# A change to a kernel

A Trainium2 kernel in raw Bass. Each change is traced through the code before it is run; then its result is given, and at the end why.

## The inputs

From the reference program:

~~~python
kernel_name = 'mk_adaln_d2_jaxref_r8_3ee3b4'
~~~

The reference program's inputs, by name, type and shape:

~~~text
L0_attn_x: float32 [1, 2048, 256]
L0_attn_Wq: float32 [256, 256]
L0_attn_bq: float32 [256]
L0_attn_Wk: float32 [256, 256]
L0_attn_bk: float32 [256]
L0_attn_Wv: float32 [256, 256]
L0_attn_bv: float32 [256]
L0_ffn_router_w: float32 [8, 256]
L0_ffn_gate_w: float32 [8, 256, 176]
L0_ffn_up_w: float32 [8, 256, 176]
L0_ffn_down_w: float32 [8, 176, 256]
L0_ffn_s_gate_w: float32 [256, 352]
L0_ffn_s_gate_b: float32 [352]
L0_ffn_s_up_w: float32 [256, 352]
L0_ffn_s_up_b: float32 [352]
L0_ffn_s_down_w: float32 [352, 256]
L0_ffn_s_down_b: float32 [256]
L0_c: float32 [1, 256]
L0_wmod: float32 [256, 1536]
L1_attn_A_l: float32 [32, 32]
L1_attn_r_l: float32 [1]
L1_attn_B_l: float32 [32, 32]
L1_attn_C_l: float32 [32, 32]
L1_ffn_weight: float32 [256, 256]
L1_ffn_bias: float32 [256]
L1_c: float32 [1, 256]
L1_wmod: float32 [256, 1536]
~~~

## The kernel

This version passes the check below. Parts that the changes do not touch are left out, as marked.

~~~python
import struct
from contextlib import ExitStack
import concourse.bass as bass
import numpy as np
from concourse import mybir
F32 = mybir.dt.float32
BF16 = mybir.dt.bfloat16
F32R = mybir.dt.float32r
ALU = mybir.AluOpType
ACT = mybir.ActivationFunctionType
AX = mybir.AxisListType
P = 128
T, D = 2048, 256
KT = D // P
NT = T // P
CH = 512
NC = T // CH
TPC = CH // P
H, DH = 16, 16
# ... lines 20 to 22 left out
MT = T // P
BLK = 6
KR = BLK * DH
NM = 3
Q_PART = (0, 0, 1, 0, 2, 1)
K_PART = (0, 1, 0, 2, 0, 1)
VW = 32
E, I, SI = 8, 176, 352
# ... lines 31 to 33 left out
LAST = IA - (NI - 1) * P
DX = 32
CR = 32
# ... lines 37 to 42 stand in the diff
    ctx = ExitStack()
    base = -(-nc.sbuf_base // 64) * 64
    top = [base]
    def region(nbytes):
        at = top[0]
# ... lines 48 to 50 left out
    def at(name, shape, dt, offset):
        return nc.alloc_sbuf_tensor_at(name, shape, dt, offset=offset)
    def new(name, shape, dt=F32):
        n = int(np.prod(shape[1:])) * (2 if dt == BF16 else 4)
        return at(name, shape, dt, region(n))
    with ctx:
# ... lines 57 to 61 left out
        bv_row = at("bv_row", [P, D], F32, wv_reg + KT * D * 4)
        sel = at("sel", [3 * CR, E * I], BF16, wv_reg)
        rows0 = new("rows0", [P, 4, D])
        GCA, GSA, GA, GB = range(4)
        mcol = [new(f"mcol{n}", [P, 12]) for n in range(2)]
        mv0, rs0 = new("mv0", [P, NT, 2]), new("rs0", [P, NT])
        mv1, rs1 = new("mv1", [P, TPC, 2]), new("rs1", [P, TPC])
# ... lines 69 to 74 stand in the diff
        mxp = new("mxp", [P, MI, 2])
        nmx = new("nmx", [P, MI])
        nm32, nmr = new("nm32", [MI, P]), new("nmr", [MI, P])
        nmp = new("nmp", [MI, NM, P], BF16)
        rec = new("rec", [P, TPC, G])
        rw = new("rw", [P, KT, E])
        rw_hi, rw_lo = new("rw_hi", [P, KT, E], F32R), new("rw_lo", [P, KT, E], F32R)
# ... lines 82 to 87 stand in the diff
        p_reg = region(2 * G * CH * 4)
        e_reg = region(8192)
        v_reg = region(MT * H * VW * 4)
        hT = at("hT", [P, KT, T], F32, hT_reg)
        kst = at("kst", [P, H, T], BF16, k_reg)
        qst = at("qst", [P, 4, G, CH], BF16, q_reg)
        xh = at("xh", [P, 2, TPC, D], F32, q_reg)
        q32 = at("q32", [P, 2, CH], F32, q_reg + 8192)
        res = at("res", [P, 2, CH], F32, q_reg + 8192 + 4096)
        qp = at("qp", [P, KT, 3, T], BF16, qp_reg)
        kp = at("kp", [P, KT, 3, T], BF16, p_reg)
# ... lines 99 to 101 left out
        att_u = at("att_u", [P, TPC, G, DH], F32, e_reg + 4096)
        xt = at("xt", [P, D], F32, e_reg + 5120)
        vp = at("vp", [P, MT, H, VW], F32, v_reg)
        wmod_sb = at("wmod_sb", [P, KT, 6 * D], F32, v_reg)
# ... lines 106 to 112 stand in the diff
        wg_raw = at("wg_raw", [P, KT, IA], F32, hT_reg)
        wg_hi, wg_lo = at("wg_hi", [P, KT, IA], F32R, qp_reg), at("wg_lo", [P, KT, IA], F32R, k0)
        wu_raw, wu_lo = at("wu_raw", [P, KT, IA], F32, k1), at("wu_lo", [P, KT, IA], F32R, k1)
        wd_raw, wd_lo = at("wd_raw", [P, NI, D], F32, k2), at("wd_lo", [P, NI, D], F32R, k2)
        wu_hi = at("wu_hi", [P, KT, IA], F32R, v_reg)
# ... lines 118 to 140 left out
        wmod1_sb = at("wmod1_sb", [P, KT, 6 * D], F32, p_reg)
# ... lines 142 to 157 left out
        ps = ctx.enter_context(nc.psum_tensor("ps", [P, 8, CH], F32))
        names = {}
        def sem(name):
# ... lines 161 to 175 stand in the diff
        mx_ps, mx_read, nmx_s = sem("mx_ps"), sem("mx_read"), sem("nmx_s")
        nmT_ps, nmT_s, nm_step, nm_s = sem("nmT_ps"), sem("nmT_s"), sem("nm_step"), sem("nm_s")
        sc_ps, p_s, pv_s, o_s, oT_ps, oT_s = sem("sc_ps"), sem("p_s"), sem("pv_s"), sem("o_s"), sem("oT_ps"), sem("oT_s")
        rec_s, att_step, att_s = sem("rec_s"), sem("att_step"), sem("att_s")
        res_step, res_s = sem("res_step"), sem("res_s")
        ffw_in = [sem(f"ffw_in{n}") for n in range(3)]
        l1_in, mod1_in = sem("l1_in"), sem("mod1_in")
        bn_go = sem("bn_go")
        wg_s, wu_hi_s, wu_s, wd_hi_s, wd_s = sem("wg_s"), sem("wu_hi_s"), sem("wu_s"), sem("wd_hi_s"), sem("wd_s")
        rw_s, wd2_s = sem("rw_s"), sem("wd2_s")
        h_hi_s, h_full_s, h_lo_s = sem("h_hi_s"), sem("h_full_s"), sem("h_lo_s")
        lg_ps, rt, ce_ps, ceT_s, sel_s = sem("lg_ps"), sem("rt"), sem("ce_ps"), sem("ceT_s"), sem("sel_s")
        lg_s, exp_s, ce_s = sem("lg_s"), sem("exp_s"), sem("ce_s")
        g_ps, u_ps, sig_s, t_s, cb_ps, full_s = (sem("g_ps"), sem("u_ps"), sem("sig_s"), sem("t_s"), sem("cb_ps"),
                                                 sem("full_s"))
        hid_hi_s, hid_lo_s, hid_used = sem("hid_hi_s"), sem("hid_lo_s"), sem("hid_used")
        y_read, y_s, xsd_s = sem("y_read"), sem("y_s"), sem("xsd_s")
        row_ps, row_s, rows1_s, gb1_s = sem("row_ps"), sem("row_s"), sem("rows1_s"), sem("gb1_s")
        ux_s, uw_ps, uw_s, s1_ps, relu_s, att_z = (sem("ux_s"), sem("uw_ps"), sem("uw_s"), sem("s1_ps"),
                                                   sem("relu_s"), sem("att_z"))
        hc_s, za_ps, za_read, za_s, xa_s = sem("hc_s"), sem("za_ps"), sem("za_read"), sem("za_s"), sem("xa_s")
        axa_ps, axa_s = sem("axa_ps"), sem("axa_s")
        bw_s, bwT_ps, bwT_s, f_ps, f_read, f_s = (sem("bw_s"), sem("bwT_ps"), sem("bwT_s"), sem("f_ps"),
                                                  sem("f_read"), sem("f_s"))
        res1_s, res1_step, xb_s, out_s = sem("res1_s"), sem("res1_step"), sem("xb_s"), sem("out_s")
        block = ctx.enter_context(nc.Block())
        kd = nc.dram_tensor("k_parts", (3, D, T), BF16, kind="Internal").ap()
        qd = nc.dram_tensor("q_parts", (3, D, T), BF16, kind="Internal").ap()
        x_v = x_in.rearrange("(t p) d -> p t d", p=P)
        out_v = out.rearrange("(t p) d -> p t d", p=P)
        def ln(n, c):
            return NC * n + c if n < 2 else NC * 2 + 2 * c + n - 2
# ... lines 208 to 210 left out
        def _(sp):
            for c in range(NC):
                sp.dma_start(x[:, TPC * c:TPC * (c + 1), :], x_v[:, TPC * c:TPC * (c + 1), :]).then_inc(x_in_s[c], 16)
            sp.dma_start(wk_sb[:], wk.rearrange("(k p) n -> p k n", p=P)).then_inc(wqk_in, 16)
# ... lines 215 to 220 stand in the diff
                             src[:, ft, :, cols]).then_inc(sem_, 16)
            def load_k(g, sem_):
                for b in range(BLK):
                    sp.dma_start(kst[DH * b:DH * (b + 1), G * g:G * (g + 1), :],
                                 kd[K_PART[b]].rearrange("(h d) n -> d h n", d=DH)[:, G * g:G * (g + 1), :]
                                 ).then_inc(sem_, 16)
            def load_q(g, c):
                for b in range(BLK):
                    sp.dma_start(qst[DH * b:DH * (b + 1), g, :, :],
                                 qd[Q_PART[b]].rearrange("(h d) n -> d h n", d=DH)[:, G * g:G * (g + 1), bass.ts(c, CH)]
                                 ).then_inc(q_in, 16)
            def store_max(slot):
                for m in range(NM):
                    sp.dma_start(qst[KR + m:KR + m + 1, slot, :, :].rearrange("p k (j n) -> p (k j) n", j=TPC),
                                 nmp[:, m, :]).then_inc(nm_in, 16)
            def load_gate_up(dst, experts, shared, sem_):
                for k in range(KT):
# ... lines 238 to 260 stand in the diff
            sp.wait_ge(nm_s, 1)
            store_max(0)
            sp.wait_ge(nm_in, 16 * NM)
            for v in range(2, G):
                load_q(v, 0)
                sp.wait_ge(q_in, 16 * BLK * (v + 1))
                sp.wait_ge(nm_s, v)
                store_max(v - 1)
                sp.wait_ge(nm_in, 16 * NM * v)
            for v in range(G, NU):
                c, g = v // NG, v % NG
                sp.wait_ge(sc_ps, G * MT * (v - NG + 1))
                load_q(g, c)
                sp.wait_ge(q_in, 16 * BLK * (v + 1))
                sp.wait_ge(nm_s, v)
                store_max((v - 1) % NG)
                sp.wait_ge(nm_in, 16 * NM * v)
# ... lines 278 to 281 left out
            sp.wait_ge(sc_ps, G * MT * (NU - 2))
            load_gate_up(wu_raw, up_w, su_w, ffw_in[1])
            sp.wait_ge(sc_ps, G * MT * (NU - 1))
# ... lines 285 to 287 left out
                         ).then_inc(ffw_in[2], 16)
            sp.dma_start(wd_raw[0:LAST, NI - 1, :], sd_w[(NI - 1 - IE) * P:SI, :]).then_inc(ffw_in[2], 16)
# ... lines 290 to 296 stand in the diff
            for c in range(NC):
                sp.wait_ge(f_s, 2 * (c + 1))
                sp.dma_start(out_v[:, TPC * c:TPC * (c + 1), :], x[:, TPC * c:TPC * (c + 1), :]).then_inc(out_s, 16)
# ... lines 300 to 307 stand in the diff
                last.then_inc(mcol_ps, 1)
            def mod_row(wmod_n, cb_n, j, bank):
                for k in range(KT):
                    last = nc.tensor.matmul(ps[:, bank, :], cb_n[:, k, :], wmod_n[:, k, CH * j:CH * (j + 1)],
                                            start=k == 0, stop=k == KT - 1)
                return last
            def transposes(n, c):
                q = ln(n, c)
                pe.wait_ge(xh_s, TPC * (q + 1))
                pe.wait_ge(hT_s, KT * q)
                for ft in range(KT):
                    for j in range(TPC):
# ... lines 320 to 364 stand in the diff
                hd, j = i // TPC, i % TPC
                for m in range(2):
                    col = CH * (2 * p + m)
                    last = nc.tensor.matmul(ps[:, 2 * p + m, :], qst[0:KR, g, hd, P * j:P * (j + 1)],
# ... lines 369 to 374 left out
            def unit(u, g, ahead, first=False, extra={}, banks=(4, 5, 6)):
                pe.wait_ge(nm_in, (u + 1) * (16 * NM))
                for t in range(MT):
# ... lines 378 to 381 left out
                    if run and i == 0:
                        pe.wait_ge(q_in, (u + 3) * (16 * BLK))
# ... lines 384 to 388 left out
                    for k in range(G):
# ... lines 390 to 402 left out
                        nc.tensor.matmul(ps[:, banks[k % len(banks)], :], kst[0:KR + NM, G * g + k, P * t:P * (t + 1)],
                                         qst[0:KR + NM, g, k, :], start=True, stop=True).then_inc(sc_ps, 1)
# ... lines 405 to 421 left out
            def weigh(g, t):
                for k in range(G):
                    last = nc.tensor.matmul(ps[VW * k:VW * (k + 1), 7, :], vp[:, t, G * g + k, :], prob[:, t % 2, k, :],
                                            start=t == 0, stop=t == MT - 1)
# ... lines 426 to 435 stand in the diff
            for i in range(LEAD):
                for p in range(2):
# ... lines 438 to 446 stand in the diff
                for g in range(1, NG + 1):
                    unit(c * NG + g, g % NG, 2)
            def turn(q, ft, bank):
# ... lines 450 to 452 left out
                last.then_inc(tr_ps, 1)
# ... lines 454 to 564 left out
                pe.wait_ge(lg_s, NC)
                turn_combine(NC - 1, 5)
# ... lines 567 to 578 stand in the diff
                return work
            chunk(0, {2: [lambda c: turn_combine(NC - 2, 5)], 5: [turn3(0)], 6: [turn3(1)], 7: [logits3], 8: [combine3], 9: [columns1],
                      10: [row1(0)], 11: [row1(1)], 12: [row1(2)]}, first=True)
# ... lines 582 to 658 left out
                for work in rest[it]:
                    work(NC)
# ... lines 661 to 668 stand in the diff
                     (AT_sb[:], AT), (BT_sb[:], BT), (CT_sb[:], CT), (r_col[:], r_l.unsqueeze(0).to_broadcast([P, 1]))]
            for dst, src in small:
                act.dma_start(dst, src, allow_slow_non_contiguous=True).then_inc(small_in, 16)
            act.wait_ge(bias0, 1)
            n_small = len(small)
            for b_sb, b in ((bg, sg_b), (bu, su_b)):
# ... lines 675 to 710 stand in the diff
                nc.scalar.activation(nm32[:], ps[0:MI, 2, 0:P], ACT.Copy).then_inc(nmT_s, 1)
            def leave_output(u):
                act.wait_ge(pv_s, (u + 1) * MT)
                nc.scalar.activation(o_sb[:], ps[:, 7, :], ACT.Copy).then_inc(o_s, 1)
            def leave_transposed(u):
# ... lines 716 to 720 left out
                nc.scalar.activation(o_tm[:].rearrange("p j k w -> p (j k w)"), ps[:, 0, :], ACT.Copy).then_inc(oT_s, 1)
# ... lines 722 to 724 left out
            def unit(u, first, ahead, extra={}, banks=(4, 5, 6)):
                for t in range(MT):
# ... lines 727 to 734 left out
                    for k in range(G):
                        act.wait_ge(sc_ps, u * (G * MT) + G * t + k + 1)
                        if k == 0 and not (first and t < 2):
                            act.wait_ge(pv_s, u * MT + t - 1)
                        nc.scalar.activation(prob[:, t % 2, k, :], ps[:, banks[k % len(banks)], :], ACT.Exp,
                                             scale=DH ** -0.5).then_inc(p_s, 1)
# ... lines 741 to 755 left out
            def chunk(c, slots, first=False):
                for it in range(NI):
# ... lines 758 to 762 left out
                    nc.scalar.activation(sig[0:rows, it % 2, :], ps[0:rows, it % 2, :], ACT.Silu,
                                         bias=bg[0:rows, it:it + 1]).then_inc(sig_s, 1)
# ... lines 765 to 773 left out
            def l1_modulate(n, ft):
                def work(c):
                    col = 0 if n == 2 else 6
                    act.wait_ge(tr_ps, KT * ln(n, c - 1) + ft + 1)
                    nc.scalar.activation(hTc[:, ft, :], ps[:, 5, :], ACT.Identity,
                                         scale=mcol[1][:, col + 2 + ft:col + 3 + ft],
                                         bias=mcol[1][:, col + ft:col + 1 + ft]).then_inc(hc_s, 1)
# ... lines 781 to 793 left out
        def _(dve):
            steps = [0]
            def then(ins):
                steps[0] += 1
                ins.then_inc(rows_step, 1)
                dve.wait_ge(rows_step, steps[0])
# ... lines 800 to 802 left out
            def statistics(n, c, complete=None):
                q = ln(n, c)
                mv = mv0[:, TPC * c:TPC * (c + 1), :] if n == 0 else mv1[:]
                if n >= 2:
                    dve.wait_ge(*complete)
                if n or c:
                    dve.wait_ge(var_s, TPC * q)
                if n >= 2:
                    dve.sem_inc(bn_go, 1)
                for j in range(TPC):
                    nc.vector.bn_stats(bn_st[:, j, :], x_cols(c * TPC + j)).then_inc(bn_s, 1)
                dve.wait_ge(bn_s, TPC * (q + 1))
                if n:
                    dve.wait_ge(xh_s, TPC * q)
                if n >= 2:
                    dve.sem_inc(bn_go, 1)
                for j in range(TPC):
                    nc.vector.bn_aggr(mv[:, j, :], bn_st[:, j, :]).then_inc(var_s, 1)
            def normalise(n, c):
                q = ln(n, c)
                dve.wait_ge(rs_s, q + 1)
                if n:
                    dve.wait_ge(tr_ps, KT * q)
                elif c >= 2:
                    dve.wait_ge(tr_ps, KT * (q - 1))
                for j in range(TPC):
                    t = TPC * c + j
                    mean, rs = (mv0[:, t, 0:1], rs0[:, t:t + 1]) if n == 0 else (mv1[:, j, 0:1], rs1[:, j:j + 1])
                    dst = xh[:, q % 2, j, :] if n == 0 else xh1[:, j, :]
                    nc.vector.tensor_scalar(dst, x_cols(t), mean, rs, ALU.subtract, ALU.mult).then_inc(xh_s, 1)
            def broadcast_c(n, cb_n):
# ... lines 834 to 845 stand in the diff
                then(nc.vector.tensor_scalar(dst, dst, 0.25, None, ALU.max))
                then(nc.vector.scalar_tensor_tensor(dst, tmp, -1.0, dst, ALU.add, ALU.mult))
            def modulation_rows(mr, rows):
                gate_row(rows[:, GA, :], mr[:, 2, :], rows[:, GCA, :])
# ... lines 850 to 900 stand in the diff
            def negative_max(v):
                dve.wait_ge(mx_read, (v + 1) * (2 * MI))
                dve.wait_ge(nmT_ps, v)
                nc.vector.tensor_reduce(nmx[:], mxp[:], AX.X, ALU.max, negate=True).then_inc(nmx_s, 1)
            def invert_sums(u):
                dve.wait_ge(oT_s, u + 1)
                nc.vector.reciprocal(rec[:], o_tm[:, :, :, DH]).then_inc(rec_s, 1)
# ... lines 908 to 934 left out
            def halves(c, ft, bank):
# ... lines 936 to 941 left out
                scale, shift = mcol[0][:, 8 + ft:9 + ft], mcol[0][:, 6 + ft:7 + ft]
# ... lines 943 to 950 left out
            def router(c, bank, col):
# ... lines 952 to 956 left out
                nc.vector.tensor_tensor(lg[:], ce[:], r4[:].unsqueeze(2).to_broadcast(all_e), ALU.subtract).then_inc(lg_s, 1)
# ... lines 958 to 976 left out
                rt_then(nc.vector.tensor_tensor(ce[:], ce[:], ce3[:, :, 0, 0:E], ALU.subtract))
                rt_then(nc.vector.tensor_copy(ce3[:, :, 1, 0:E], ce[:]))
                nc.vector.tensor_tensor(ce3[:, :, 2, 0:E], ce[:], ce3[:, :, 1, 0:E], ALU.subtract).then_inc(ce_s, 1)
            def combine_rows(c, bank):
# ... lines 981 to 986 stand in the diff
            def both_halves(c):
                for ft in range(KT):
                    halves(c, ft, 1)
            unit(NU - 2, False, 1, extra={11: [begin_feed], 12: [lambda: normalise(1, 0)]})
# ... lines 991 to 1005 left out
            nc.vector.tensor_tensor(wu_lo[:, :, early], wu_raw[:, :, early], wu_hi[:, :, early].bitcast(F32),
                                    ALU.subtract).then_inc(wu_s, 1)
            invert_sums(NU - 1)
            dve.wait_ge(wu_hi_s, 2)
            nc.vector.tensor_tensor(wu_lo[:, :, late], wu_raw[:, :, late], wu_hi[:, :, late].bitcast(F32),
                                    ALU.subtract).then_inc(wu_s, 1)
# ... lines 1012 to 1014 left out
            def chunk(c, slots, first=False):
                for it in range(NI):
# ... lines 1017 to 1030 left out
                    nc.vector.tensor_tensor(hid_lo[0:rows, it % 2, :], full, hid_hi[0:rows, it % 2, :].bitcast(F32),
                                            ALU.subtract).then_inc(hid_lo_s, 1)
                    for work in slots.get(it, ()):
                        work(c)
            def gate_sums(c):
                dve.wait_ge(hid_used, (c + 1) * NI)
                gb = rows0[:, GB, :].unsqueeze(1).to_broadcast([P, TPC, D])
                nc.vector.tensor_tensor(xh1[:], ps[:, 6:8, :].rearrange("p b (j d) -> p (b j) d", j=2), gb,
                                        ALU.mult).then_inc(y_read, 1)
            def row1(j):
                def work(c):
                    dve.wait_ge(row_ps, j + 1)
                    nc.vector.tensor_copy(mrow1[:, 2 * j:2 * j + 2, :].rearrange("p a d -> p (a d)"),
                                          ps[:, 5, :]).then_inc(row_s, 1)
                return work
            def rows_of_l1(c):
# ... lines 1047 to 1050 left out
                nc.vector.tensor_tensor(gb1[:], b1_row[:], rows1[:, GB, :], ALU.mult).then_inc(gb1_s, 1)
                nc.vector.tensor_scalar(rows1[:, RGA, :], rows1[:, GA, :], r_col[:, 0:1], None, ALU.mult).then_inc(rows1_s, 1)
            def complete3(c):
                dve.wait_ge(att_s, NU)
                statistics(1, NC - 1)
            chunk(0, {2: [lambda c: combine_rows(NC - 2, 5), lambda c: (dve.wait_ge(att_s, NU), broadcast_c(1, cb1))],
                      3: [complete3],
# ... lines 1058 to 1064 stand in the diff
                then(nc.vector.scalar_tensor_tensor(ux[:], mrow1[0:DX, 1, :], 1.0, xh1[0:DX, 0, :], ALU.add, ALU.mult))
                nc.vector.tensor_tensor(ux[:], ux[:], mrow1[0:DX, 0, :], ALU.add).then_inc(ux_s, 1)
            def leave_uw(c):
# ... lines 1068 to 1070 left out
            def add_product(c, half, ready, read, done, row):
                d = c - 1
                dve.wait_ge(ready, 2 * d + half + 1)
                nc.vector.tensor_tensor(yt2[:], ps[:, 5, :].rearrange("p (j d) -> p j d", j=2),
                                        rows1[:, row, :].unsqueeze(1).to_broadcast([P, 2, D]), ALU.mult).then_inc(read, 1)
                dve.wait_ge(read, 2 * d + half + 1)
                xs = x_cols(d * TPC + 2 * half, 2)
                nc.vector.tensor_tensor(xs, xs, yt2[:].rearrange("p j d -> p (j d)"), ALU.add).then_inc(done, 1)
# ... lines 1079 to 1103 left out
            def binarise(c):
# ... lines 1105 to 1107 left out
                for k in range(KT):
                    ins = nc.vector.tensor_scalar(bw[:, k, :], bw[:, k, :], -1.0, alpha[:, k:k + 1], ALU.add, ALU.mult)
# ... lines 1110 to 1138 left out
        def _(pool):
            setup = [0]
            def then(ins):
                setup[0] += 1
                ins.then_inc(res_step, 1)
                pool.wait_ge(res_step, setup[0])
            then(nc.gpsimd.memset(m05[:], -0.5))
            then(nc.gpsimd.memset(ident[:], 0.0))
            nc.gpsimd.affine_select(ident[:], ident[:], [[-1, P]], ALU.not_equal, 1.0, base=0,
# ... lines 1148 to 1155 stand in the diff
                mv, rs = (mv0, rs0) if n == 0 else (mv1, rs1)
                pool.wait_ge(var_s, TPC * (q + 1))
                nc.gpsimd.tensor_scalar(veps[:], mv[:, cols, 1], EPS, None, ALU.add).then_inc(veps_s, 1)
                pool.wait_ge(veps_s, q + 1)
                nc.gpsimd.tensor_tensor(rs[:, cols], veps[:], m05[:], ALU.pow).then_inc(rs_s, 1)
# ... lines 1161 to 1171 stand in the diff
                nc.gpsimd.tensor_copy(nmp[:, 0, :], nm32[:]).then_inc(nm_step, 1)
                pool.wait_ge(nm_step, v * 3 + 1)
                nc.gpsimd.tensor_tensor(nmr[:], nm32[:], nmp[:, 0, :], ALU.subtract).then_inc(nm_step, 1)
# ... lines 1175 to 1177 left out
                nc.gpsimd.tensor_tensor(nmp[:, 2, :], nmr[:], nmp[:, 1, :], ALU.subtract).then_inc(nm_s, 1)
# ... lines 1179 to 1185 left out
            def add_attention(u, c, g):
                pool.wait_ge(rec_s, u + 1)
                nc.gpsimd.tensor_tensor(att_u[:], o_tm[:, :, :, 0:DH], rec[:].unsqueeze(3).to_broadcast([P, TPC, G, DH]),
                                        ALU.mult).then_inc(att_step, 1)
# ... lines 1190 to 1192 left out
                nc.gpsimd.tensor_tensor(flat, flat, rows0[:, GA, w * g:w * (g + 1)].unsqueeze(1).to_broadcast([P, TPC, w]),
                                        ALU.mult).then_inc(att_step, 1)
# ... lines 1195 to 1278 left out
            for d in range(NC):
# ... lines 1280 to 1284 left out
                for j in range(TPC):
# ... lines 1286 to 1290 left out
                    ins = nc.gpsimd.tensor_tensor(x[:, t, :], x[:, t, :], xt1[:], ALU.add)
# ... lines 1292 to 1329 left out
~~~

## The check

Each version is built for the chip and then run in the instruction-level simulator with its race detector on. The run must end, and the outputs must be finite and agree with the reference within bounds. A version can fail by a data race, a semaphore race, a deadlock, NaN or inf, wrong values, a read of memory that it has not written, or a refusal by the build. The simulator fills memory that was never written with NaN and refuses most reads of bytes that still belong to an earlier tile.

## Change 1, to the kernel above

~~~diff
--- before.py
+++ after.py
@@ -37,6 +37,11 @@
 EARLY = 4
 EPS = 1e-5
 LEAD = 4
+PROJECTIONS = [("k", 0), ("k", 1), ("q", 0), ("k", 2), ("k", 3), ("q", 1), ("q", 2), ("q", 3)]
+ITEMS = [(which, c, ft) for which, c in PROJECTIONS for ft in range(KT)]
+EASY = 10
+FILL = [("v", 0), ("v", 1), ("i", 10), ("i", 11)] + [("v", i) for i in range(2, 8)] + [("i", n) for n in range(12, 16)]
+AHEAD = 2
 MI = G * TPC
 def build(nc, x_in, wq, bq, wk, bk, wv, bv, routerT, gate_w, up_w, down_w, sg_w, sg_b, su_w, su_b,
           sd_w, sd_b, c0, wmod0, AT, r_l, BT, CT, w1, b1, c1, wmod1, out):
@@ -69,6 +74,7 @@
         bn_st = new("bn_st", [P, TPC, 6])
         veps = new("veps", [P, TPC])
         m05 = new("m05", [P, TPC])
+        ones = new("ones", [P, P])
         c_col = [new(f"c_col{n}", [P, KT]) for n in range(2)]
         c_sil = [new(f"c_sil{n}", [P, KT]) for n in range(2)]
         bq_col, bk_col = new("bq_col", [P, KT]), new("bk_col", [P, KT])
@@ -82,6 +88,7 @@
         bg, bu = new("bg", [P, NI]), new("bu", [P, NI])
         AT_sb, BT_sb, CT_sb = new("AT_sb", [DX, DX]), new("BT_sb", [DX, DX]), new("CT_sb", [DX, DX])
         r_col = new("r_col", [P, 1])
+        wq_sb = new("wq_sb", [P, KT, D])
         k_reg = region(H * T * 2)
         q_reg = region(4 * G * CH * 2)
         qp_reg = region(KT * 3 * T * 2)
@@ -106,7 +113,6 @@
         mrow = at("mrow", [P, 6, D], F32, v_reg + 12288)
         cb = at("cb", [P, KT, P], F32, v_reg + 18432)
         wk_sb = at("wk_sb", [P, KT, D], F32, v_reg + 28672)
-        wq_sb = at("wq_sb", [P, KT, D], F32, v_reg + 30720)
         W_B = KT * IA * 4
         SPARE = H * T * 2 // 4
         k0, k1, k2, k3 = (k_reg + SPARE * g for g in range(4))
@@ -161,15 +167,17 @@
             names[name] = ctx.enter_context(nc.semaphore(name))
             return names[name]
         x_in_s = [sem(f"x_loaded{c}") for c in range(NC)]
+        c0_in, mod_a, r2_s, mrow_read, ones_s = (sem("c0_in"), sem("mod_a"), sem("r2_s"), sem("mrow_read"),
+                                                 sem("ones_s"))
         mod_in, wqk_in, wv_in, small_in = sem("mod_in"), sem("wqk_in"), sem("wv_in"), sem("small_in")
         consts, bias0 = sem("consts"), sem("bias0")
         c_ready, cb_ready, mcol_ps, mrow_ps = sem("c_ready"), sem("cb_ready"), sem("mcol_ps"), sem("mrow_ps")
         mcol_ready, mrow_ready, rows_step = sem("mcol_ready"), sem("mrow_ready"), sem("rows_step")
         bn_s, var_s, veps_s, rs_s, xh_s = sem("bn_s"), sem("var_s"), sem("veps_s"), sem("rs_s"), sem("xh_s")
         tr_ps, hT_s = sem("tr_ps"), sem("hT_s")
-        proj_ps, q32_s, hi_s, r_s, mid_s, split_s = (sem("proj_ps"), sem("q32_s"), sem("hi_s"), sem("r_s"),
+        proj_ps, q32_s, r_s, mid_s, split_s = (sem("proj_ps"), sem("q32_s"), sem("r_s"),
                                                      sem("mid_s"), sem("split_s"))
-        v_ps, v_s, vconst = sem("v_ps"), sem("v_s"), sem("vconst")
+        v_ps, v_s, vb_s, vconst = sem("v_ps"), sem("v_s"), sem("vb_s"), sem("vconst")
         kst_in = [sem(f"kst_in{g}") for g in range(3)]
         kd_out, qd_out = sem("kd_out"), sem("qd_out")
         kst_one, q_in, nm_in = sem("kst_one"), sem("q_in"), sem("nm_in")
@@ -215,6 +223,10 @@
             sp.dma_start(wq_sb[:], wq.rearrange("(k p) n -> p k n", p=P)).then_inc(wqk_in, 16)
             sp.dma_start(wv_sb[:], wv.rearrange("(k p) n -> p k n", p=P)).then_inc(wv_in, 16)
             sp.dma_start(bv_row[:], bv.unsqueeze(0).to_broadcast([P, D])).then_inc(wv_in, 16)
+            sp.wait_ge(ones_s, 1)
+            for m in range(NM):
+                sp.dma_start(kst[KR + m:KR + m + 1].rearrange("p h t -> p (h t)").rearrange("p (a b) -> p a b", a=P)[:, :, :],
+                             ones[:].bitcast(BF16)).then_inc(kst_one, 16)
             def store_parts(src, dst, ft, c, sem_):
                 cols = slice(CH * c, CH * (c + 1))
                 sp.dma_start(dst[:, P * ft:P * (ft + 1), cols].rearrange("a p n -> p a n"),
@@ -238,23 +250,24 @@
                     sp.dma_start(dst[:, :, 0:E * I].rearrange("p k (e i) -> p k e i", e=E)[:, k],
                                  experts.rearrange("e (k p) i -> k p e i", p=P)[k]).then_inc(sem_, 16)
                 sp.dma_start(dst[:, :, E * I:IA], shared.rearrange("(k p) i -> p k i", p=P)).then_inc(sem_, 16)
-            for c in range(NC):
-                for ft in range(KT):
-                    sp.wait_ge(split_s, KT * c + ft + 1)
-                    store_parts(kp, kd, ft, c, kd_out)
+            def store_items(lo, hi):
+                for n in range(lo, hi):
+                    which, c, ft = ITEMS[n]
+                    sp.wait_ge(split_s, n + 1)
+                    if which == "k":
+                        store_parts(kp, kd, ft, c, kd_out)
+                    else:
+                        store_parts(qp, qd, ft, c, qd_out)
+            store_items(0, EASY)
+            sp.wait_ge(qd_out, 16 * KT)
+            load_q(0, 0)
             sp.wait_ge(kd_out, 16 * KT * NC)
             load_k(0, kst_in[0])
-            for c in range(NC):
-                for ft in range(KT):
-                    sp.wait_ge(split_s, KT * NC + KT * c + ft + 1)
-                    store_parts(qp, qd, ft, c, qd_out)
-                if c == 0:
-                    sp.wait_ge(qd_out, 16 * KT)
-                    load_q(0, 0)
-                    load_k(1, kst_in[1])
-                    sp.wait_ge(q_in, 16 * BLK)
-                    load_q(1, 0)
-                    sp.wait_ge(q_in, 16 * BLK * 2)
+            load_k(1, kst_in[1])
+            sp.wait_ge(q_in, 16 * BLK)
+            load_q(1, 0)
+            sp.wait_ge(q_in, 16 * BLK * 2)
+            store_items(EASY, len(ITEMS))
             load_k(2, kst_in[2])
             load_k(3, kst_in[2])
             sp.wait_ge(qd_out, 16 * KT * NC)
@@ -290,7 +303,7 @@
             sp.wait_ge(pv_s, MT * NU)
             sp.dma_start(wmod1_sb[:], wmod1.rearrange("(k p) n -> p k n", p=P)).then_inc(mod1_in, 16)
             sp.wait_ge(row_ps, 3)
-            sp.wait_ge(mcol_ps, 2)
+            sp.wait_ge(mcol_ps, 3)
             sp.dma_start(sdb_row[:], sd_b.unsqueeze(0).to_broadcast([P, D])).then_inc(l1_in, 16)
             sp.dma_start(b1_row[:], b1.unsqueeze(0).to_broadcast([P, D])).then_inc(l1_in, 16)
             sp.dma_start(w1_sb[:], w1.rearrange("(k p) n -> p k n", p=P)).then_inc(l1_in, 16)
@@ -300,8 +313,8 @@
             sp.wait_ge(out_s, 16 * NC)
         @block.tensor
         def _(pe):
-            def mod_columns(n, wmod_n, bank):
-                for j in range(12):
+            def mod_columns(n, wmod_n, bank, cols):
+                for j in cols:
                     for k in range(KT):
                         last = nc.tensor.matmul(ps[:, bank, j:j + 1], wmod_n[:, k, P * j:P * (j + 1)],
                                                 c_sil[n][:, k:k + 1], start=k == 0, stop=k == KT - 1)
@@ -320,45 +333,58 @@
                         last = nc.tensor.transpose(ps[:, ft, P * j:P * (j + 1)],
                                                    xh[:, q % 2, j, P * ft:P * (ft + 1)], ident[:])
                     last.then_inc(tr_ps, 1)
-            def project(i, w, c, ft):
+            def project(n):
+                which, c, ft = ITEMS[n]
+                w = wk_sb if which == "k" else wq_sb
                 pe.wait_ge(hT_s, KT * (c + 1))
-                if i >= 2:
-                    pe.wait_ge(q32_s, i - 1)
+                if n >= 2:
+                    pe.wait_ge(q32_s, n - 1)
                 for k in range(KT):
-                    last = nc.tensor.matmul(ps[:, 2 + i % 2, :], w[:, k, P * ft:P * (ft + 1)],
+                    last = nc.tensor.matmul(ps[:, 4 + n % 2, :], w[:, k, P * ft:P * (ft + 1)],
                                             hT[:, k, CH * c:CH * (c + 1)], start=k == 0, stop=k == KT - 1)
                 last.then_inc(proj_ps, 1)
-            pe.wait_ge(mod_in, 32)
-            pe.wait_ge(c_ready, 1)
-            pe.wait_ge(cb_ready, 1)
-            mod_columns(0, wmod_sb, 7)
-            for j in range(3):
-                last = mod_row(wmod_sb, cb, j, 4 + j)
-            last.then_inc(mrow_ps, 1)
-            pe.wait_ge(consts, 1)
-            transposes(0, 0)
-            pe.wait_ge(wqk_in, 32)
-            for c in range(1, NC):
-                transposes(0, c)
-                for ft in range(KT):
-                    project(KT * (c - 1) + ft, wk_sb, c - 1, ft)
-            for ft in range(KT):
-                project(KT * (NC - 1) + ft, wk_sb, NC - 1, ft)
-            for c in range(NC):
-                for ft in range(KT):
-                    project(KT * NC + KT * c + ft, wq_sb, c, ft)
-            pe.wait_ge(wv_in, 32)
-            for i in range(MT // 2):
-                if i < 2:
-                    pe.wait_ge(mrow_ready, 1)
-                else:
+            def project_v(i):
+                if i >= 2:
                     pe.wait_ge(v_s, i - 1)
                 for j in range(2):
                     for k in range(KT):
-                        last = nc.tensor.matmul(ps[:, 4 + i % 2, D * j:D * (j + 1)],
+                        last = nc.tensor.matmul(ps[:, 6 + i % 2, D * j:D * (j + 1)],
                                                 hT[:, k, P * (2 * i + j):P * (2 * i + j + 1)], wv_sb[:, k, :],
                                                 start=k == 0, stop=k == KT - 1)
                 last.then_inc(v_ps, 1)
+            def fill(i):
+                which, n = FILL[i]
+                if which == "v":
+                    project_v(n)
+                else:
+                    project(n)
+            pe.wait_ge(consts, 1)
+            transposes(0, 0)
+            pe.wait_ge(mod_a, 16)
+            pe.wait_ge(c_ready, 1)
+            mod_columns(0, wmod_sb, 7, range(4))
+            transposes(0, 1)
+            pe.wait_ge(wqk_in, 32)
+            project(0)
+            project(1)
+            transposes(0, 2)
+            for n in range(2, 6):
+                project(n)
+            transposes(0, 3)
+            for n in range(6, EASY):
+                project(n)
+            pe.wait_ge(mod_in, 32)
+            pe.wait_ge(cb_ready, 1)
+            pe.wait_ge(hT_s, KT * NC)
+            for j in range(3):
+                last = mod_row(wmod_sb, cb, j, j)
+            last.then_inc(mrow_ps, 1)
+            pe.wait_ge(mcol_ready, 1)
+            mod_columns(0, wmod_sb, 7, range(6, 10))
+            pe.wait_ge(wv_in, 32)
+            pe.wait_ge(mcol_ready, 2)
+            for i in range(AHEAD):
+                fill(i)
             def maxima(g, i, p, n):
                 if not isinstance(n, int) or n >= 2:
                     pe.wait_ge(mx_read, n - 1)
@@ -426,10 +452,12 @@
                 last.then_inc(pv_s, 1)
             pe.wait_ge(kst_in[0], 16 * BLK)
             pe.wait_ge(q_in, 16 * BLK)
-            pe.wait_ge(q32_s, 2 * KT * NC)
+            pe.wait_ge(mrow_read, 1)
             for i in range(MI):
                 for p in range(2):
                     maxima(0, i, p, 2 * i + p)
+                if i + AHEAD < len(FILL):
+                    fill(i + AHEAD)
             max_row(0, 2 * MI)
             pe.wait_ge(kst_in[1], 16 * BLK)
             pe.wait_ge(q_in, 16 * BLK * 2)
@@ -438,9 +466,10 @@
                     if i == 0 and p == 1:
                         pe.wait_ge(nmT_s, 1)
                     maxima(1, i, p, 2 * MI + 2 * i + p)
-            pe.wait_ge(v_s, MT // 2)
+            pe.wait_ge(vb_s, MT // 2)
             pe.wait_ge(vconst, 1)
-            pe.wait_ge(kst_one, 1)
+            pe.wait_ge(kst_one, 16 * NM)
+            pe.wait_ge(q32_s, len(ITEMS))
             pe.wait_ge(kst_in[2], 32 * BLK)
             unit(0, 0, 2, first=True)
             with pe.Fori(0, NC - 1) as c:
@@ -567,12 +596,12 @@
             def columns1(c):
                 pe.wait_ge(ceT_s, NC)
                 pe.wait_ge(mod1_in, 16)
-                mod_columns(1, wmod1_sb, 5)
+                mod_columns(1, wmod1_sb, 5, (0, 1, 2, 3, 6, 7, 8, 9))
             def row1(j):
                 def work(c):
                     if j == 0:
                         pe.wait_ge(cb_ready, 2)
-                        pe.wait_ge(mcol_ready, 2)
+                        pe.wait_ge(mcol_ready, 3)
                     else:
                         pe.wait_ge(row_s, j)
                     mod_row(wmod1_sb, cb1, j, 5).then_inc(row_ps, 1)
@@ -661,8 +690,13 @@
             l1_feed(1)(NC)
         @block.scalar
         def _(act):
-            act.dma_start(c_col[0][:], c0.rearrange("o (k p) -> p (o k)", p=P), allow_slow_non_contiguous=True).then_inc(mod_in, 16)
-            act.dma_start(wmod_sb[:], wmod0.rearrange("(k p) n -> p k n", p=P)).then_inc(mod_in, 16)
+            act.dma_start(c_col[0][:], c0.rearrange("o (k p) -> p (o k)", p=P), allow_slow_non_contiguous=True).then_inc(c0_in, 16)
+            wmod_v = wmod0.rearrange("(k p) n -> p k n", p=P)
+            for j in range(3):
+                cols = slice(CH * j, CH * (j + 1))
+                act.dma_start(wmod_sb[:, :, cols], wmod_v[:, :, cols]).then_inc(mod_in if j else mod_a, 16)
+            act.wait_ge(c0_in, 16)
+            nc.scalar.activation(c_sil[0][:], c_col[0][:], ACT.Silu).then_inc(c_ready, 1)
             small = [(bk_col[:], bk.rearrange("(k p) -> p k", p=P)), (bq_col[:], bq.rearrange("(k p) -> p k", p=P)),
                      (c_col[1][:], c1.rearrange("o (k p) -> p (o k)", p=P)),
                      (rw[:], routerT.rearrange("(k p) e -> p k e", p=P)),
@@ -675,36 +709,38 @@
                 act.dma_start(b_sb[:, IE:NI - 1], b[0:(NI - 1 - IE) * P].rearrange("(t p) -> p t", p=P),
                               allow_slow_non_contiguous=True).then_inc(small_in, 16)
                 act.dma_start(b_sb[0:LAST, NI - 1:NI], b[(NI - 1 - IE) * P:SI].unsqueeze(1)).then_inc(small_in, 16)
-            act.wait_ge(mod_in, 32)
             act.wait_ge(small_in, 16 * (n_small + 4))
-            for n in range(2):
-                last = nc.scalar.activation(c_sil[n][:], c_col[n][:], ACT.Silu)
-            last.then_inc(c_ready, 1)
-            act.wait_ge(consts, 1)
-            def modulate(n, c):
-                q = ln(n, c)
-                for ft in range(KT):
-                    act.wait_ge(tr_ps, KT * q + ft + 1)
-                    nc.scalar.activation(hT[:, ft, CH * c:CH * (c + 1)], ps[:, ft, :], ACT.Identity,
-                                         scale=mcol[0][:, 2 + ft:3 + ft],
-                                         bias=mcol[0][:, ft:1 + ft]).then_inc(hT_s, 1)
-            def proj(i, b_col, ft):
-                act.wait_ge(proj_ps, i + 1)
-                if i >= 2:
-                    act.wait_ge(split_s, i - 1)
-                nc.scalar.activation(q32[:, i % 2, :], ps[:, 2 + i % 2, :], ACT.Identity,
-                                     bias=b_col[:, ft:ft + 1]).then_inc(q32_s, 1)
-            act.wait_ge(mcol_ready, 1)
-            modulate(0, 0)
-            for c in range(1, NC):
-                modulate(0, c)
-                for ft in range(KT):
-                    proj(KT * (c - 1) + ft, bk_col, ft)
-            for ft in range(KT):
-                proj(KT * (NC - 1) + ft, bk_col, ft)
-            for c in range(NC):
-                for ft in range(KT):
-                    proj(KT * NC + KT * c + ft, bq_col, ft)
+            nc.scalar.activation(c_sil[1][:], c_col[1][:], ACT.Silu).then_inc(c_ready, 1)
+            def parts_of(n):
+                which, c, ft = ITEMS[n]
+                return (kp if which == "k" else qp)[:, ft, :, CH * c:CH * (c + 1)]
+            def middle(n):
+                if n < EASY:
+                    act.wait_ge(r_s, n + 1)
+                else:
+                    act.wait_ge(r2_s, n - EASY + 1)
+                nc.scalar.activation(parts_of(n)[:, 1], res[:, n % 2, :], ACT.Copy).then_inc(mid_s, 1)
+            def item(n):
+                which, c, ft = ITEMS[n]
+                bias = (bk_col if which == "k" else bq_col)[:, ft:ft + 1]
+                act.wait_ge(proj_ps, n + 1)
+                nc.scalar.activation(parts_of(n)[:, 0], ps[:, 4 + n % 2, :], ACT.Identity, bias=bias)
+                nc.scalar.activation(q32[:, n % 2, :], ps[:, 4 + n % 2, :], ACT.Identity, bias=bias).then_inc(q32_s, 1)
+            for n in range(EASY):
+                item(n)
+                if n:
+                    middle(n - 1)
+            middle(EASY - 1)
+            act.wait_ge(mrow_ready, 1)
+            for which, n in FILL:
+                if which == "v":
+                    act.wait_ge(v_ps, n + 1)
+                    nc.scalar.activation(vp[:, 2 * n:2 * n + 2, :, 0:DH].rearrange("p j h d -> p (j h) d"),
+                                         ps[:, 6 + n % 2, :].rearrange("p (j h d) -> p (j h) d", j=2, h=H),
+                                         ACT.Copy).then_inc(v_s, 1)
+                else:
+                    item(n)
+                    middle(n)
             def max_rows(v):
                 act.wait_ge(nmT_ps, v + 1)
                 act.wait_ge(nm_s, v)
@@ -834,12 +870,18 @@
                 for k in range(KT):
                     last = nc.vector.tensor_copy(cb_n[:, k, :], c_sil[n][:, k:k + 1].to_broadcast([P, P]))
                 last.then_inc(cb_ready, 1)
-            def columns(n, bank):
-                dve.wait_ge(mcol_ps, n + 1)
-                then(nc.vector.tensor_copy(mcol[n][:], ps[:, bank, 0:12]))
+            def columns(n, bank, lo, hi, ready):
+                dve.wait_ge(mcol_ps, ready)
+                then(nc.vector.tensor_copy(mcol[n][:, lo:hi], ps[:, bank, lo:hi]))
                 for a in (2, 8):
-                    last = nc.vector.tensor_scalar(mcol[n][:, a:a + 2], mcol[n][:, a:a + 2], 1.0, None, ALU.add)
+                    if lo <= a < hi:
+                        last = nc.vector.tensor_scalar(mcol[n][:, a:a + 2], mcol[n][:, a:a + 2], 1.0, None, ALU.add)
                 last.then_inc(mcol_ready, 1)
+            def modulate(c):
+                for ft in range(KT):
+                    dve.wait_ge(tr_ps, KT * c + ft + 1)
+                    nc.vector.tensor_scalar(hT[:, ft, CH * c:CH * (c + 1)], ps[:, ft, :], mcol[0][:, 2 + ft:3 + ft],
+                                            mcol[0][:, ft:1 + ft], ALU.mult, ALU.add).then_inc(hT_s, 1)
             def gate_row(dst, src, tmp):
                 then(nc.vector.tensor_scalar(tmp, src, 0.0, 2.0, ALU.is_ge, ALU.mult))
                 then(nc.vector.scalar_tensor_tensor(dst, src, -1.0, src, ALU.mult, ALU.max))
@@ -850,51 +892,44 @@
                 gate_row(rows[:, GB, :], mr[:, 5, :], rows[:, GCA, :])
                 then(nc.vector.scalar_tensor_tensor(rows[:, GCA, :], mr[:, 1, :], 1.0, rows[:, GA, :], ALU.add, ALU.mult))
                 return nc.vector.tensor_tensor(rows[:, GSA, :], mr[:, 0, :], rows[:, GA, :], ALU.mult)
-            def split(i, parts, ft, c):
-                b, cols = i % 2, slice(CH * c, CH * (c + 1))
-                dve.wait_ge(q32_s, i + 1)
-                nc.vector.tensor_copy(parts[:, ft, 0, cols], q32[:, b, :]).then_inc(hi_s, 1)
-                dve.wait_ge(hi_s, i + 1)
-                nc.vector.tensor_tensor(res[:, b, :], q32[:, b, :], parts[:, ft, 0, cols], ALU.subtract).then_inc(r_s, 1)
-                dve.wait_ge(r_s, i + 1)
-                nc.vector.tensor_copy(parts[:, ft, 1, cols], res[:, b, :]).then_inc(mid_s, 1)
-                dve.wait_ge(mid_s, i + 1)
-                nc.vector.tensor_tensor(parts[:, ft, 2, cols], res[:, b, :], parts[:, ft, 1, cols],
-                                        ALU.subtract).then_inc(split_s, 1)
-            dve.wait_ge(x_in_s[0], 16)
-            statistics(0, 0)
-            dve.wait_ge(c_ready, 1)
-            broadcast_c(0, cb)
-            columns(0, 7)
-            normalise(0, 0)
-            dve.wait_ge(x_in_s[1], 16)
-            statistics(0, 1)
-            normalise(0, 1)
-            dve.wait_ge(mrow_ps, 1)
-            for j in range(3):
-                ins = nc.vector.tensor_copy(mrow[:, 2 * j:2 * j + 2, :].rearrange("p a d -> p (a d)"), ps[:, 4 + j, :])
-            then(ins)
-            modulation_rows(mrow, rows0).then_inc(mrow_ready, 1)
-            for c in range(2, NC):
+            def residue(n):
+                which, c, ft = ITEMS[n]
+                dve.wait_ge(q32_s, n + 1)
+                if n >= 2:
+                    dve.wait_ge(split_s, n - 1)
+                hi = (kp if which == "k" else qp)[:, ft, 0, CH * c:CH * (c + 1)]
+                nc.vector.tensor_tensor(res[:, n % 2, :], q32[:, n % 2, :], hi, ALU.subtract).then_inc(r_s, 1)
+            for c in range(2):
                 dve.wait_ge(x_in_s[c], 16)
                 statistics(0, c)
                 normalise(0, c)
-                for ft in range(KT):
-                    split(KT * (c - 2) + ft, kp, ft, c - 2)
-            for c in range(2, NC):
-                for ft in range(KT):
-                    split(KT * c + ft, kp, ft, c)
-            for c in range(NC):
-                for ft in range(KT):
-                    split(KT * NC + KT * c + ft, qp, ft, c)
-            dve.wait_ge(wv_in, 32)
-            dve.wait_ge(vconst, 1)
-            for i in range(MT // 2):
-                dve.wait_ge(v_ps, i + 1)
-                nc.vector.tensor_tensor(vp[:, 2 * i:2 * i + 2, :, 0:DH],
-                                        ps[:, 4 + i % 2, :].rearrange("p (j h d) -> p j h d", j=2, h=H),
-                                        bv_row[:].rearrange("p (h d) -> p h d", h=H).unsqueeze(1).to_broadcast([P, 2, H, DH]),
-                                        ALU.add).then_inc(v_s, 1)
+            dve.wait_ge(c_ready, 1)
+            broadcast_c(0, cb)
+            columns(0, 7, 0, 4, 1)
+            dve.wait_ge(mcol_ready, 1)
+            modulate(0)
+            dve.wait_ge(x_in_s[2], 16)
+            statistics(0, 2)
+            normalise(0, 2)
+            modulate(1)
+            dve.wait_ge(x_in_s[3], 16)
+            statistics(0, 3)
+            normalise(0, 3)
+            residue(0)
+            residue(1)
+            modulate(2)
+            for n in range(2, 6):
+                residue(n)
+            modulate(3)
+            for n in range(6, EASY):
+                residue(n)
+            dve.wait_ge(mrow_ps, 1)
+            for j in range(3):
+                ins = nc.vector.tensor_copy(mrow[:, 2 * j:2 * j + 2, :].rearrange("p a d -> p (a d)"), ps[:, j, :])
+            ins.then_inc(mrow_read, 1)
+            dve.wait_ge(mrow_read, 1)
+            columns(0, 7, 6, 10, 2)
+            modulation_rows(mrow, rows0).then_inc(mrow_ready, 1)
             def reduce_pair(i, p, n):
                 dve.wait_ge(mx_ps, n + 1)
                 nc.vector.tensor_reduce(mxp[:, i, p:p + 1], ps[:, 2 * p:2 * p + 2, :], AX.XY, ALU.max).then_inc(mx_read, 1)
@@ -981,6 +1016,7 @@
                 dve.wait_ge(ce_ps, c + 1)
                 nc.vector.tensor_copy(ceT[:, CH * c:CH * (c + 1)], ps[0:3 * CR, bank, :]).then_inc(ceT_s, 1)
             def begin_feed():
+                dve.wait_ge(mcol_ready, 2)
                 dve.wait_ge(qd_out, 16 * KT * NC)
                 dve.wait_ge(att_s, NG * (NC - 1))
                 statistics(1, 0)
@@ -1058,7 +1094,7 @@
                       4: [lambda c: normalise(1, NC - 1)],
                       5: [lambda c: halves(NC - 1, 0, 5)], 6: [lambda c: halves(NC - 1, 1, 5)],
                       7: [lambda c: router(NC - 1, 5, 0)], 8: [lambda c: combine_rows(NC - 1, 5)],
-                      9: [lambda c: columns(1, 5)], 10: [row1(0)], 11: [row1(1)], 12: [row1(2)], 13: [rows_of_l1]},
+                      9: [lambda c: columns(1, 5, 0, 10, 3)], 10: [row1(0)], 11: [row1(1)], 12: [row1(2)], 13: [rows_of_l1]},
                   first=True)
             def first_tokens(c):
                 dve.wait_ge(xh_s, TPC * (ln(2, 0) + 1))
@@ -1148,8 +1184,7 @@
                                     channel_multiplier=1).then_inc(consts, 1)
             pool.wait_ge(consts, 1)
             one_pair = struct.unpack("<f", struct.pack("<I", 0x3F803F80))[0]
-            nc.gpsimd.memset(kst[KR:KR + NM].rearrange("p h t -> p (h t)").bitcast(F32), one_pair).then_inc(kst_one, 1)
-            pool.wait_ge(kst_one, 1)
+            nc.gpsimd.memset(ones[:], one_pair).then_inc(ones_s, 1)
             def deviation(n, c):
                 q = ln(n, c)
                 cols = slice(TPC * c, TPC * (c + 1)) if n == 0 else slice(0, TPC)
@@ -1161,11 +1196,34 @@
                 pool.wait_ge(rs_s, q + 1)
             for c in range(NC):
                 deviation(0, c)
-            pool.wait_ge(proj_ps, 2 * KT * NC)
+            def residue(n):
+                which, c, ft = ITEMS[n]
+                pool.wait_ge(q32_s, n + 1)
+                pool.wait_ge(split_s, n - 1)
+                hi = (kp if which == "k" else qp)[:, ft, 0, CH * c:CH * (c + 1)]
+                nc.gpsimd.tensor_tensor(res[:, n % 2, :], q32[:, n % 2, :], hi, ALU.subtract).then_inc(r2_s, 1)
+            def last_part(n):
+                which, c, ft = ITEMS[n]
+                pool.wait_ge(mid_s, n + 1)
+                parts = (kp if which == "k" else qp)[:, ft, :, CH * c:CH * (c + 1)]
+                nc.gpsimd.tensor_tensor(parts[:, 2], res[:, n % 2, :], parts[:, 1], ALU.subtract).then_inc(split_s, 1)
+            for n in range(EASY):
+                last_part(n)
+            pool.wait_ge(proj_ps, EASY)
             pool.wait_ge(mrow_ready, 1)
             nc.gpsimd.memset(vp[:, :, :, DH + 1:VW], 0.0)
             nc.gpsimd.memset(vp[:, :, :, DH], 1.0).then_inc(vconst, 1)
             pool.wait_ge(vconst, 1)
+            pool.wait_ge(wv_in, 32)
+            for which, n in FILL:
+                if which == "v":
+                    pool.wait_ge(v_s, n + 1)
+                    v_n = vp[:, 2 * n:2 * n + 2, :, 0:DH]
+                    nc.gpsimd.tensor_tensor(v_n, v_n, bv_row[:].rearrange("p (h d) -> p h d", h=H).unsqueeze(1)
+                                            .to_broadcast([P, 2, H, DH]), ALU.add).then_inc(vb_s, 1)
+                else:
+                    residue(n)
+                    last_part(n)
             def split_max(v):
                 pool.wait_ge(nmT_s, v + 1)
                 pool.wait_ge(nm_in, v * (16 * NM))
~~~

### Trace

1. Hunks in order.
 - Constants: PROJECTIONS, ITEMS, EASY=10, FILL, AHEAD=2.
 - `ones` [P,P] and `wq_sb` become new regions; the old `wq_sb` at v_reg+30720 goes.
 - Semaphores c0_in, mod_a, r2_s, mrow_read, ones_s, vb_s added; hi_s dropped.
 - SP: ones rows of kst by three DMAs; `store_items` with a new load order; mcol_ps 2 becomes 3.
 - PE: mod_columns takes columns; projections in banks 4/5, V in 6/7, mod rows in 0..2; fills inside the maxima loop.
 - ACT: wmod in three DMAs, Silu split in two, `item`/`middle`, V copies.
 - DVE: `columns(lo,hi)`, `modulate`, `residue`; V bias gone.
 - Pool: `ones` memset, `residue`, `last_part`, V bias.

2. Space. `ones` adds 512 B and `wq_sb` 2048 B. With G=4, the large regions are k 65536, q 16384, qp 24576, p 16384, e 8192, v 32768, hT and x 16384 each, rows0 4096, wv about 3072: 203776. Small tensors after the change, rounded to 32, come to about 6600, so roughly 210400 against the about 208 KiB that the Trainium skill gives as usable. Lines 57 to 61 and the base are left out, so the sum is not exact, but it fits as formed.

3. ones. kst[KR+m] is 16*2048 = 32768 bf16, viewed [1,128,256]; the source is 128 fp32 per partition, 256 bf16, on 128 partitions. The [1,a,b] against [a,b] form matches `store_max`. SP waits `ones_s, 1`; PE waits `kst_one, 16 * NM` = 48, the full sum. load_k touches partitions 0..95 only. Closed.

4. Modulation columns. range(4) reads wmod columns 0..511, the DMA on mod_a; range(6,10) reads 768..1279, after `mod_in, 32`, its two DMAs. mcol_ps runs 1, 2, 3 and mcol_ready 1, 2, 3, matching the waits in `columns`, row1, SP and begin_feed. Does `columns(1, 5, 0, 10, 3)` read unwritten PSUM? mod_columns(1) skips 4 and 5, but bank 5 was filled on all 128 partitions by earlier scores; the bytes are finite and mcol[1][:,4:6] has no printed reader (l1_modulate uses 0..3 and 6..9). Closed.

5. Start-up order, for deadlock. DVE does normalise 0 and 1, then `columns` waits mcol_ps 1. PE needs xh_s 4 for transposes(0,0), then mod_a and c_ready: available. modulate(0) gives hT_s 2, freeing transposes(0,1). normalise(0,2) waits tr_ps 2, modulate(1) tr_ps 3 and 4. PE then does project(0), project(1), and transposes(0,2) waits hT_s 4, xh_s 12: both earlier on DVE. residue(0), residue(1) need q32_s 1, 2, from projects 0 and 1. modulate(2) needs tr_ps 6. residue(2) waits split_s 1: middle(0) follows item(1), and Pool's deviations need var_s 16, issued before residue(0). transposes(0,3) needs hT_s 6 and xh_s 16. project(8) needs hT_s 8 from modulate(3), ahead of residue(6) on DVE. No cycle.

6. q32 and res reuse. item(2) overwrites q32[0]; middle(0), earlier on ACT, waited r_s 1, so residue(0) has read it. item(10) follows middle(9), r_s 10, covering residue(8). item(12) follows middle(10), r2_s 1. residue(n) waits split_s n-1, so last_part(n-2) and, through mid_s, middle(n-2) have read res. The high part has no increment of its own: the copy to `parts_of(n)[:, 0]` precedes the q32 activation carrying q32_s. The Trainium skill states ScalarE is strict FIFO, and the passing code's Silu pair signals on its last activation alone. Closed.

7. PSUM. project(n) waits q32_s n-1, so bank 4+n%2 was read by item(n-2). Mod rows use banks 0..2 after hT_s 8, so the transposes were read; maxima wait mrow_read. project_v(1) enters bank 7 after mcol_ready 2, so DVE has left it. project_v(i) waits v_s i-1. Units use 4..7 after vb_s 8 and q32_s 16. All same-bank pairs are ordered.

8. v_reg. vp overlays wmod, mrow, cb and wk. Pool's memset waits proj_ps 10 (k items are 0..3 and 6..9, so wk is finished) and mrow_ready. mrow_ready follows `columns(..., 2)`, so the second mod_columns has finished, and modulation_rows ends with it, so mrow is read. ACT waits mrow_ready before its V copies, and project_v comes after project(9) on PE. q items 10..15 run after vp is written, but wq has its own region. Memset columns 16..31 and ACT columns 0..15 are disjoint; Pool's bias add waits v_s n+1 and wv_in 32, and PE waits vb_s 8.

9. SP ordering. store_items(0,10) waits split_s up to 10; items 4 and 5 make qd_out 32, eight k stores make kd_out 128. load_q(0,0) and load_q(1,0) fill q_reg 0..8191, over xh, whose last transposes precede item 9. PE's first maxima need only kst_in[0] and q_in 96, issued before store_items(10,16), so the fills cannot hang. The q32/res bytes, qst slots 2 and 3, are loaded only after qd_out 256, which implies split_s 16.

10. Fill loop. FILL has 14 entries; two run ahead, i=0..11 issue the rest, MI is 16. PE, ACT and Pool walk the same list. At item 10, ACT waits r2_s 1; Pool needs q32_s 11 and split_s 9, both available. At item 15, project waits q32_s 14. max_rows and split_max come after, each reachable. DVE meanwhile serves reduce_pair.

11. Removed waits. ACT no longer waits consts; its new lines read only biases, c_col, PSUM and parts, with `small_in` still waited. c_sil[1] now signals c_ready 2, which no printed line waits on: its later readers are ordered through q32_s, later on ACT. DVE's dropped vconst and wv_in waits move to PE and Pool. The sel writer over bv_row is left out; Pool's reads of bv_row end before vb_s 8, ahead of every unit.

12. Pool operands are all SBUF, as its lack of PSUM access requires; V's PSUM read sits on ACT. The riskiest new access is ACT and Pool writing vp over wk and wmod while projections continue, closed by `pool.wait_ge(proj_ps, EASY)`, mrow_ready and the moved `wq_sb`. No fault was found; the forecast is a pass, with the unprinted lines and the space margin as residue.

Verdict before the run: it passes the check (chance of passing: 82 in 100).

### Result

The version passed the check.

## Why change 1 passed

A near version was refused by the build:

~~~text
ValueError: I-7920 (InstTensorTensor): ins[0], tensor 'ps', is in PSUM, which the Pool engine (nc.gpsimd) cannot read or write, and the compiler refuses it. Issue this instruction on nc.vector or nc.scalar, or give it a tensor in SBUF
  line 1371, in kernel: build(nc, *args)
  line 1159, in build: @block.gpsimd
  line 1206, in _: nc.gpsimd.tensor_tensor(vp[:, 2 * n:2 * n + 2, :, 0:DH],
~~~

From that version to this one (the hunks that bear on the fault; 5 others are left out):

~~~diff
--- before.py
+++ after.py
@@ -178,5 +178,5 @@
         proj_ps, q32_s, r_s, mid_s, split_s = (sem("proj_ps"), sem("q32_s"), sem("r_s"),
                                                      sem("mid_s"), sem("split_s"))
-        v_ps, v_s, vconst = sem("v_ps"), sem("v_s"), sem("vconst")
+        v_ps, v_s, vb_s, vconst = sem("v_ps"), sem("v_s"), sem("vb_s"), sem("vconst")
         kst_in = [sem(f"kst_in{g}") for g in range(3)]
         kd_out, qd_out = sem("kd_out"), sem("qd_out")
@@ -467,5 +467,5 @@
                         pe.wait_ge(nmT_s, 1)
                     maxima(1, i, p, 2 * MI + 2 * i + p)
-            pe.wait_ge(v_s, MT // 2)
+            pe.wait_ge(vb_s, MT // 2)
             pe.wait_ge(vconst, 1)
             pe.wait_ge(kst_one, 16 * NM)
@@ -727,7 +727,19 @@
                 nc.scalar.activation(parts_of(n)[:, 0], ps[:, 4 + n % 2, :], ACT.Identity, bias=bias)
                 nc.scalar.activation(q32[:, n % 2, :], ps[:, 4 + n % 2, :], ACT.Identity, bias=bias).then_inc(q32_s, 1)
+            for n in range(EASY):
+                item(n)
                 if n:
                     middle(n - 1)
-            middle(len(ITEMS) - 1)
+            middle(EASY - 1)
+            act.wait_ge(mrow_ready, 1)
+            for which, n in FILL:
+                if which == "v":
+                    act.wait_ge(v_ps, n + 1)
+                    nc.scalar.activation(vp[:, 2 * n:2 * n + 2, :, 0:DH].rearrange("p j h d -> p (j h) d"),
+                                         ps[:, 6 + n % 2, :].rearrange("p (j h d) -> p (j h) d", j=2, h=H),
+                                         ACT.Copy).then_inc(v_s, 1)
+                else:
+                    item(n)
+                    middle(n)
             def max_rows(v):
                 act.wait_ge(nmT_ps, v + 1)
@@ -1203,9 +1218,8 @@
             for which, n in FILL:
                 if which == "v":
-                    pool.wait_ge(v_ps, n + 1)
-                    nc.gpsimd.tensor_tensor(vp[:, 2 * n:2 * n + 2, :, 0:DH],
-                                            ps[:, 6 + n % 2, :].rearrange("p (j h d) -> p j h d", j=2, h=H),
-                                            bv_row[:].rearrange("p (h d) -> p h d", h=H).unsqueeze(1).to_broadcast([P, 2, H, DH]),
-                                            ALU.add).then_inc(v_s, 1)
+                    pool.wait_ge(v_s, n + 1)
+                    v_n = vp[:, 2 * n:2 * n + 2, :, 0:DH]
+                    nc.gpsimd.tensor_tensor(v_n, v_n, bv_row[:].rearrange("p (h d) -> p h d", h=H).unsqueeze(1)
+                                            .to_broadcast([P, 2, H, DH]), ALU.add).then_inc(vb_s, 1)
                 else:
                     residue(n)
~~~

The easiest place to break was taking the V bias off VectorE, because V leaves TensorE in PSUM banks 6 and 7 and Pool cannot read there. ScalarE empties the bank: `ps[:, 6 + n % 2, :].rearrange("p (j h d) -> p (j h) d", j=2, h=H)` is copied into `vp` with `.then_inc(v_s, 1)`. Pool waits `pool.wait_ge(v_s, n + 1)` and adds `bv_row` to `v_n`, an SBUF view, with `.then_inc(vb_s, 1)`. TensorE starts its units only after `pe.wait_ge(vb_s, MT // 2)`, the full eight. The bank itself is reusable earlier, at `v_s`, since only the ScalarE copy reads it.

The near version's `nc.gpsimd.tensor_tensor(vp[:, 2 * n:2 * n + 2, :, 0:DH],` took the `ps` view as an input. The build refused that instruction: ins[0], tensor 'ps', "is in PSUM, which the Pool engine (nc.gpsimd) cannot read or write". The message states the rule, and the Trainium skill's PSUM page agrees: GpSimd never touches PSUM. A TensorE wait on `v_s` alone would not cover the last bias adds; they would then be ordered only through later Pool work, by way of other waits such as `q32_s` and `nm_in` (not run).

On a chip. No chip run of this version is shown, and a pass in the simulator leaves that open.

The trace in hindsight. The forecast was right. Step 12 decided it ("Pool operands are all SBUF", with V's PSUM read on ACT), backed by step 8's `v_s` and `vb_s` waits.

Two wordings in step 9 are false. "loaded only after qd_out 256": the line is `sp.wait_ge(qd_out, 16 * KT * NC)`, which is 16*2*4 = 128, from eight q stores. "need only kst_in[0] and q_in 96": the code also has `pe.wait_ge(mrow_read, 1)`. Neither changes the conclusion. Step 11 is also wrong that ACT's new lines read "parts": `middle` reads `res` and writes the parts. Nor do both of DVE's dropped waits "move": PE and Pool already waited `vconst`, and PE already waited `wv_in`, so only Pool's `wv_in` wait is new. Step 8's "q items 10..15 run after vp is written" is loose, since items 10 and 11 precede `project_v(2)` on PE; the separate `wq_sb` region makes the order harmless.

The pass settles that step 2's sum fits, which rested on left-out lines, and, for the simulator, step 6's signalling on the second activation alone. Step 7's "All same-bank pairs are ordered" also rested partly on left-out lines.

To carry over. When elementwise work on a matmul result moves to Pool, check that another engine first copies it from PSUM to SBUF, and that the consumer waits on Pool's own increment rather than on the copy's.
